# A change to a kernel

A Trainium2 kernel in raw Bass. Each change is traced through the code before it is run; then its result is given, and at the end why.

## The inputs

From the reference program:

~~~python
kernel_name = 'mk_decoder_postln_d1_seqx_r4_ea8e71'
~~~

The reference program's inputs, by name, type and shape:

~~~text
x: float32 [32, 256, 256]
ctx_1024: float32 [32, 256, 256]
mask_Bx1x1xS2_ik0: int32 [32, 1, 1, 256]
L0_attn_wq: float32 [256, 256]
L0_attn_wk: float32 [256, 256]
L0_attn_wv: float32 [256, 256]
L0_xattn_Wq: float32 [256, 256]
L0_xattn_bq: float32 [256]
L0_xattn_Wk: float32 [256, 256]
L0_xattn_bk: float32 [256]
L0_xattn_Wv: float32 [256, 256]
L0_xattn_bv: float32 [256]
L0_xattn_Wo: float32 [256, 256]
L0_xattn_bo: float32 [256]
L0_ffn_router_w: float32 [256, 8]
L0_ffn_router_b: float32 [8]
L0_ffn_w1: float32 [8, 256, 1024]
L0_ffn_b1: float32 [8, 1024]
L0_ffn_w2: float32 [8, 1024, 256]
L0_ffn_b2: float32 [8, 256]
~~~

## The kernel

This version passes the check below. Parts that the changes do not touch are left out, as marked.

~~~python
from contextlib import ExitStack
import numpy as np
import concourse.bass as bass
from concourse import mybir
F32 = mybir.dt.float32
BF16 = mybir.dt.bfloat16
U32 = mybir.dt.uint32
I32 = mybir.dt.int32
ALU = mybir.AluOpType
ACT = mybir.ActivationFunctionType
AX = mybir.AxisListType
P = 128
D = 256
H = 16
R = D // H
S = 256
T2 = S // P
KD = D // P
STRIP = 32
MASK_ROW, MAX_ROW = R, R + 1
SCORE_ROWS, SHIFT_ROWS = R + 1, R + 2
SCALE = 1.0 / 4.0
MASK_VALUE = -1.0e9 / SCALE
EPS = 1e-5
HG = 4
GROUPS_OF_4 = H // HG
DUOS = H // 2
S_BANKS, W_BANKS = 2, 4
SELF, CROSS = 0, 1
Q, K = 0, 1
E = 8
F = 1024
TOP = 2
TILES = 32 * T2
TOKENS = 32 * S
CAP = -(-32 * S * 5 // (E * 4))
ROWS = E * CAP
SKIP = 4 * ROWS
CT = 5
CHUNK = CT * P
CHUNKS = ROWS // CHUNK
HALF = CHUNK // 2
FT = F // P
GT = 8
GROUPS = TILES // GT
SPARE = CAP // P
ROW = D + 2
def s_bank(T, p):
    return p % S_BANKS
def shifted_head(p):
    return p ^ 2
class Steps:
    def __init__(self, sem, per):
        self.sem, self.per = sem, per
    def count(self, b, k=None):
        return b * self.per + (self.per if k is None else k)
    def due(self, b, k=None):
        value = self.count(b, k)
        return not isinstance(value, int) or value > 0
class Drams:
    def __init__(self):
        self.slots = self.sums = None
    def make(self, nc):
        self.slots = nc.dram_tensor("slot_rows_dram", (ROWS, ROW), F32).ap()
        self.sums = nc.dram_tensor("sums_dram", (TOKENS + SPARE * P, D), F32).ap()
DRAMS = Drams()
class Tally:
    def __init__(self):
        self.n = 0
    def one(self):
        self.n += 1
        return self.n
def attention(nc, x_rows, x_cols, ctx_cols, mask_cols, w_self, w_cross, biases, tables, router, x2_out,
# ... lines 74 to 76 left out
    with ctx:
        def sb(name, shape, dt=F32):
            return ctx.enter_context(nc.sbuf_tensor(name, shape, dt))
        def steps(name, per):
            return Steps(ctx.enter_context(nc.semaphore(name)), per)
        def both(name, per_self, per_cross=None):
            return [steps(name + "_self", per_self), steps(name + "_cross", per_cross or per_self)]
# ... lines 84 to 138 left out
        pick = sb("pick", [P, TOP, T2, E])
        chosen = sb("chosen", [P, T2, E], BF16)
        base = sb("base", [P, TOP, T2])
        carry = sb("carry", [P, E])
        pos = sb("pos", [P, T2, E])
        at_pos = sb("at_pos", [P, TOP, T2, E])
        own = sb("own", [P, TOP, T2])
        slot_f = sb("slot_f", [P, TOP, T2])
        beyond = sb("beyond", [P, TOP, T2])
        slot_u = sb("slot_u", [P, TOP, T2], U32)
        token = sb("token", [P, T2])
        expert = sb("expert", [P, E])
        count_i = sb("count_i", [P, SPARE], I32)
        token_i = sb("token_i", [P, T2], I32)
        expert_i = sb("expert_i", [P, E], I32)
        upto_f = sb("upto_f", [P, P])
        upto = sb("upto_b", [P, P], BF16)
        ones_b = sb("ones_b", [P, P], BF16)
        ps_s = ctx.enter_context(nc.psum_tensor("ps_s", [P, S_BANKS, T2, S], F32))
        ps_e = ctx.enter_context(nc.psum_tensor("ps_e", [P, 2, T2, S], F32))
        ps_w = ctx.enter_context(nc.psum_tensor("ps_w", [P, W_BANKS, 512], F32))
        load_w = steps("load_w", 16 * 16)
        src_in = both("src_in", 16)
        res_in = steps("res_in", 16)
        max_in = both("max_in", 2 * 4 * 16)
        x2_sent = steps("x2_sent", 16)
        consts = steps("consts", 9)
        masks = steps("masks", 4)
        zeroed = steps("zeroed", 2)
        tables_made = steps("tables_made", 6)
        top = steps("top", 5)
        grew = steps("grew", 1)
        shared = steps("shared", 2)
        chose = steps("chose", 4)
        count_mm = steps("count_mm", 1)
        count_ev = steps("count_ev", 2)
        slotted = steps("slotted", 8)
        owned = steps("owned", 1)
        rows_sent = steps("rows_sent", TOP)
        gone = steps("gone", 16 * TOP * T2)
        slots_zero = ctx.enter_context(nc.semaphore("slots_zero"))
        v_mm = both("v_mm", 1)
        v_ev = both("v_ev", 1)
        qk_mm = both("qk_mm", 2)
        qk_ev = both("qk_ev", 6, 2)
        pad = both("pad", 2, 5)
        tr_mm = both("tr_mm", 4)
        tr_ev = both("tr_ev", 4)
        s_mm = both("s_mm", DUOS)
        s_max = both("s_max", H)
        neg_mm = both("neg_mm", 2)
        neg_ev = both("neg_ev", 2)
        e_mm = both("e_mm", DUOS)
        e_exp = both("e_exp", H)
        pv_mm = both("pv_mm", H // HG)
        pv_ev = both("pv_ev", H // HG)
        o_mm = both("o_mm", 2)
        ln = both("ln", 12, 11)
        ln_r = both("ln_r", 2)
        col_mm = both("col_mm", 1)
        col_ev = both("col_ev", 1)
        proj_mm = steps("proj_mm", 1)
        x1b_made = steps("x1b_made", 1)
        x2T_mm = steps("x2T_mm", 1)
        x2T_ev = steps("x2T_ev", 1)
        r_mm = steps("r_mm", 1)
        r_ev = steps("r_ev", 1)
        fences = {e: ctx.enter_context(nc.semaphore("fence_" + e)) for e in ("pool", "dve")}
        loop_first = 4
        def slots_of(emit, eng):
            def step(i):
                emit(i, SELF, CROSS, i, i - 2)
                emit(i, CROSS, SELF, i - 1, i)
            last_full = NB - 2
            for i in range(loop_first):
                step(i)
            with eng.Fori(loop_first, last_full + 1) as i:
                step(i)
            for i in range(last_full + 1, NB + 3):
                step(i)
        def there(b):
            return not isinstance(b, int) or 0 <= b < NB
        def before(T, b):
            other = b - 2 if T == SELF else b + 1
            return min(other, NB - 1) if isinstance(other, int) else other
        def by_head(a, t):
            return a[:, t, :].rearrange("p (m r) -> p m r", r=R)
        def max_columns(X, p):
            g, j = divmod(p, HG)
            return smax[X][:, :].rearrange("p (f j g t) -> p f j g t", f=2, j=HG, g=2)[:, g // 2, j:j + 2, g % 2, :]
        at = [dict(out_rows=1, x2_columns=5, project=(1, 2, 5, 6), values=(3, 3), columns=4, route=7,
                   stack_k=7, stack_q=7),
              dict(out_rows=1, project=(1, 2, 3, 3), columns=3, values=(4, 5), count=4, project_out=5,
                   stack_k=6, stack_q=7)]
        MAX1, STACK_K1, STACK_Q1, MAX0 = 0, 0, 1, 4
        uses = []
        for X, Y, oX, oY in ((SELF, CROSS, 0, -2), (CROSS, SELF, -1, 0)):
            a = at[X]
            for m in range(DUOS):
                if m == 0:
                    uses.append(("pv", X, 3, oX - 1))
                elif m % 2 == 0:
                    uses.append(("pv", Y, m // 2 - 1, oY))
                if m == a["out_rows"]:
                    uses += [("out_rows", X, 0, oX - 1), ("out_rows", X, 1, oX - 1)]
                if m == MAX1:
                    uses.append(("max_rows", Y, 1, oY))
                if m == STACK_K1:
                    uses.append(("stack_k", X, 1, oX))
                if m == STACK_Q1:
                    uses.append(("stack_q", X, 1, oX))
                if m == a.get("x2_columns"):
                    uses.append(("x2_columns", CROSS, 0, -3))
                for n in (0, 2):
                    if m == a["project"][n]:
                        uses.append(("project", Y, n // 2, oY + 1))
                if m == a["columns"]:
                    uses.append(("columns", X, 0, oX - 1))
                if m == a["values"][0]:
                    uses.append(("values", X, 0, oX))
                if m == a.get("project_out"):
                    uses.append(("project_out", CROSS, 0, oX - 1))
                if m == MAX0:
                    uses.append(("max_rows", X, 0, oX))
                if m == a.get("count"):
                    uses.append(("count", CROSS, 0, -3))
                if m == a["stack_k"]:
                    uses.append(("stack_k", Y, 0, oY + 1))
                if m == a["stack_q"]:
                    uses.append(("stack_q", Y, 0, oY + 1))
                if m == a.get("route"):
                    uses.append(("route", CROSS, 0, -3))
        bank_of = {use[:3]: n % W_BANKS for n, use in enumerate(uses)}
        def bank(name, T, k=0):
            return bank_of[name, T, k]
        def work(name, T, k=0):
            return ps_w[:, bank(name, T, k), :]
        def reader(name, T, b, k=0):
            return {
                "pv": (pv_ev[T], b, k + 1), "out_rows": (ln[T], b, 2 + 2 * k), "values": (v_ev[T], b, 1),
                "columns": (col_ev[T], b, 1), "project_out": (ln[CROSS], b, 5), "x2_columns": (x2T_ev, b, 1),
                "route": (r_ev, b, 1), "count": (count_ev, b, 2),
                "project": (qk_ev[T], b, (k + 1) * qk_ev[T].per // T2), "max_rows": (neg_ev[T], b, k + 1),
                "stack_k": (tr_ev[T], b, 2 * k + 1), "stack_q": (tr_ev[T], b, 2 * k + 2),
            }[name]
        def readers_after(i):
            return {bank(name, T, k): reader(name, T, i + o, k) for name, T, k, o in uses}
        block = ctx.enter_context(nc.Block())
        def load_src(sp, T, b):
            cols = (x_cols, ctx_cols)[T]
            if isinstance(b, int) and b == 0:
                a = cols[0:1]
            else:
                a = cols[bass.ds(b, 1)]
            sp.dma_start(src[T][:, :, :], a.rearrange("b (k p) s -> p (b k) s", p=P)).then_inc(src_in[T].sem, 16)
        def load_res(sp, b):
            a = x_rows[0:1] if isinstance(b, int) and b == 0 else x_rows[bass.ds(b, 1)]
            sp.dma_start(x_res[:, :, :], a.rearrange("b (t p) d -> p (b t) d", p=P)).then_inc(res_in.sem, 16)
        @block.sync
        def _(sp):
            loads = [
                (wqk[SELF][:, :, :], w_self["qk"].rearrange("(k p) n -> p k n", p=P)),
                (src[SELF][:, :, :], None),
                (wv[SELF][:, :, :], w_self["v"].rearrange("(k p) n -> p k n", p=P)),
                (wqk[CROSS][:, :, 0:D], w_cross["q"].rearrange("(k p) n -> p k n", p=P)),
                (wqk[CROSS][:, :, D:2 * D], w_cross["k"].rearrange("(k p) n -> p k n", p=P)),
                (wv[CROSS][:, :, :], w_cross["v"].rearrange("(k p) n -> p k n", p=P)),
                (wo[:, :, :], w_cross["o"].rearrange("(k p) n -> p k n", p=P)),
                (rope_c[:, :, :], tables["cos"].rearrange("(t p) r -> p t r", p=P)),
                (rope_s[:, :, :], tables["sin"].rearrange("(t p) r -> p t r", p=P)),
                (ident[:, :], tables["ident"]),
                (mask_i[:, :], mask_cols),
                (rw[:, :, :], router["w"].rearrange("(k p) e -> p k e", p=P)),
                (rb[:, :], router["b"].partition_broadcast(P)),
                (bias_qk[:, 0:D], biases["q"].partition_broadcast(P)),
                (bias_qk[:, D:2 * D], biases["k"].partition_broadcast(P)),
                (bias_v[:, :], biases["v"].partition_broadcast(P)),
                (bias_o[:, :], biases["o"].partition_broadcast(P)),
            ]
            n = 0
            for dst, a in loads:
                if a is None:
                    load_src(sp, SELF, 0)
                else:
                    sp.dma_start(dst, a).then_inc(load_w.sem, 16)
# ... lines 324 to 332 left out
            def store_x2(b):
                sp.wait_ge(ln[CROSS].sem, ln[CROSS].count(b))
                if x2_sent.due(b - 1):
                    sp.wait_ge(x2_sent.sem, x2_sent.count(b - 1))
                sp.dma_start(DRAMS.sums[bass.ds(b * S, S), :].rearrange("(t p) d -> p t d", p=P),
                             x2[:, :, :]).then_inc(x2_sent.sem, 16)
            def place_maxima(T, b, half):
                sp.wait_ge(neg_ev[T].sem, neg_ev[T].count(b, half + 1))
                if max_in[T].due(b - 1):
                    sp.wait_ge(max_in[T].sem, max_in[T].count(b - 1))
                for j in range(HG):
                    row = STRIP * j + MAX_ROW
                    sp.dma_start(stack[T][row:row + 1, Q, 2 * half:2 * half + 2, :],
                                 nrows[T][half][4 * j:4 * j + 4, :]).then_inc(max_in[T].sem, 16)
# ... lines 347 to 364 left out
        def _(pe):
# ... lines 366 to 370 left out
            def take_bank(name, T, b, k=0):
                n = bank(name, T, k)
                if n in held:
                    steps_of, at_b, at_k = held[n]
                    pe.wait_ge(steps_of.sem, steps_of.count(at_b, at_k))
                held[n] = reader(name, T, b, k)
            def values(X, b, t):
                if t == 0:
                    pe.wait_ge(src_in[X].sem, src_in[X].count(b))
                    take_bank("values", X, b)
                for k in range(KD):
                    mm = nc.tensor.matmul(work("values", X)[:, t * D:(t + 1) * D], src[X][:, k, t * P:(t + 1) * P],
                                          wv[X][:, k, :], start=(k == 0), stop=(k == KD - 1))
                if t == T2 - 1:
                    mm.then_inc(v_mm[X].sem, 1)
            def project(Y, b, n):
                half, piece = divmod(n, 2)
                if piece == 0:
                    take_bank("project", Y, b, half)
                if n == 0:
                    pe.wait_ge(src_in[Y].sem, src_in[Y].count(b))
                out = work("project", Y, half)
                if Y == SELF:
                    mm = nc.tensor.matmul(out, src[SELF][:, piece, half * P:(half + 1) * P], wqk[SELF][:, piece, :],
# ... lines 395 to 405 left out
            def make_stack(name, Y, b, half):
                part = K if name == "stack_k" else Q
                if Y == CROSS and part == Q:
                    pe.wait_ge(qk_ev[CROSS].sem, qk_ev[CROSS].count(b))
# ... lines 410 to 419 left out
            def strip(h, rows):
                return slice(STRIP * (h % HG), STRIP * (h % HG) + rows)
# ... lines 422 to 462 left out
            def with_values(Y, b, g):
# ... lines 464 to 473 left out
                mm.then_inc(pv_mm[Y].sem, 1)
            def out_rows(X, b, t):
                pe.wait_ge(pv_ev[X].sem, pv_ev[X].count(b))
                take_bank("out_rows", X, b, t)
                for g in range(4):
                    mm = nc.tensor.transpose(work("out_rows", X, t)[:, g * P:(g + 1) * P], outT[X][:, g, t * P:(t + 1) * P], ident[:, :])
                mm.then_inc(o_mm[X].sem, 1)
            def columns(X, b):
                pe.wait_ge(ln[X].sem, ln[X].count(b, 12 if X == SELF else 4))
                take_bank("columns", X, b)
                rows = x1 if X == SELF else att2
                for k in range(KD):
                    for t in range(T2):
                        mm = nc.tensor.transpose(work("columns", X)[:, k * S + t * P:k * S + (t + 1) * P],
                                                 rows[:, t, k * P:(k + 1) * P], ident[:, :])
                mm.then_inc(col_mm[X].sem, 1)
            def project_out(b):
                pe.wait_ge(col_ev[CROSS].sem, col_ev[CROSS].count(b))
                take_bank("project_out", CROSS, b)
                for t in range(T2):
                    for k in range(KD):
                        mm = nc.tensor.matmul(work("project_out", CROSS)[:, t * D:(t + 1) * D],
                                              attT[:, k, t * P:(t + 1) * P], wo[:, k, :],
                                              start=(k == 0), stop=(k == KD - 1))
                mm.then_inc(proj_mm.sem, 1)
            def x2_columns(b):
                pe.wait_ge(ln[CROSS].sem, ln[CROSS].count(b))
                take_bank("x2_columns", CROSS, b)
                for k in range(KD):
                    for t in range(T2):
                        mm = nc.tensor.transpose(work("x2_columns", CROSS)[:, k * S + t * P:k * S + (t + 1) * P],
                                                 x2[:, t, k * P:(k + 1) * P], ident[:, :])
                mm.then_inc(x2T_mm.sem, 1)
            def route(b):
                pe.wait_ge(x2T_ev.sem, x2T_ev.count(b))
                take_bank("route", CROSS, b)
                for t in range(T2):
                    for k in range(KD):
                        mm = nc.tensor.matmul(work("route", CROSS)[:, t * 8:(t + 1) * 8], x2T[:, k, t * P:(t + 1) * P],
                                              rw[:, k, :], start=(k == 0), stop=(k == KD - 1))
                mm.then_inc(r_mm.sem, 1)
            def count(b):
                pe.wait_ge(chose.sem, chose.count(b, 3))
                take_bank("count", CROSS, b)
                out = work("count", CROSS)
                nc.tensor.matmul(out[:, 0:E], upto[:, :], chosen[:, 0, :], start=True, stop=True)
                nc.tensor.matmul(out[:, E:2 * E], upto[:, :], chosen[:, 1, :], start=True, stop=False)
                nc.tensor.matmul(out[:, E:2 * E], ones_b[:, :], chosen[:, 0, :], start=False, stop=True)
                nc.tensor.matmul(out[:, 2 * E:3 * E], ones_b[:, :], chosen[:, 0, :], start=True, stop=False)
                nc.tensor.matmul(out[:, 2 * E:3 * E], ones_b[:, :], chosen[:, 1, :], start=False, stop=True)\
                  .then_inc(count_mm.sem, 1)
            def max_rows(X, b, half):
                pe.wait_ge(s_max[X].sem, s_max[X].count(b, H // 2 * (half + 1)))
                take_bank("max_rows", X, b, half)
                nc.tensor.transpose(work("max_rows", X, half)[0:H, 0:P], smax[X][:, H * half:H * (half + 1)],
                                    ident[:, :]).then_inc(neg_mm[X].sem, 1)
            def emit(i, X, Y, bX, bY):
                if X == SELF and (not isinstance(i, int) or loop_first <= i < NB):
                    held.update(readers_after(i - 1))
                a = at[X]
                for m in range(DUOS):
                    duo(X, bX, Y, bY, m)
                    if m == 0 and there(bX - 1):
                        with_values(X, bX - 1, 3)
                    elif m > 0 and m % 2 == 0 and there(bY):
                        with_values(Y, bY, m // 2 - 1)
                    if there(bX - 1) and m == a["out_rows"]:
                        out_rows(X, bX - 1, 0)
                        out_rows(X, bX - 1, 1)
                    if there(bY) and m == MAX1:
                        max_rows(Y, bY, 1)
                    if there(bX) and m == STACK_K1:
                        make_stack("stack_k", X, bX, 1)
                    if there(bX) and m == STACK_Q1:
                        make_stack("stack_q", X, bX, 1)
                    if there(i - 3) and m == a.get("x2_columns"):
                        x2_columns(i - 3)
                    for n in range(4):
                        if there(bY + 1) and m == a["project"][n]:
                            project(Y, bY + 1, n)
                    if there(bX - 1) and m == a["columns"]:
                        columns(X, bX - 1)
                    for t in range(T2):
                        if there(bX) and m == a["values"][t]:
                            values(X, bX, t)
                    if there(bX - 1) and m == a.get("project_out"):
                        project_out(bX - 1)
                    if there(bX) and m == MAX0:
                        max_rows(X, bX, 0)
                    if there(i - 3) and m == a.get("count"):
                        count(i - 3)
                    if there(bY + 1) and m == a["stack_k"]:
                        make_stack("stack_k", Y, bY + 1, 0)
                    if there(bY + 1) and m == a["stack_q"]:
                        make_stack("stack_q", Y, bY + 1, 0)
                    if there(i - 3) and m == a.get("route"):
                        route(i - 3)
            for n in range(4):
                project(SELF, 0, n)
            make_stack("stack_k", SELF, 0, 0)
            make_stack("stack_q", SELF, 0, 0)
            slots_of(emit, pe)
        @block.scalar
        def _(act):
            def stack_columns(name, Y, b, half):
                part = K if name == "stack_k" else Q
                act.wait_ge(tr_mm[Y].sem, tr_mm[Y].count(b, 2 * half + (1 if part == K else 2)))
                if part == K and e_mm[Y].due(b - 1, 4 * half + 4):
                    act.wait_ge(e_mm[Y].sem, e_mm[Y].count(b - 1, 4 * half + 4))
                nc.scalar.copy(stack[Y][:, part, 2 * half:2 * half + 2, :],
                               work(name, Y, half).rearrange("p (g s) -> p g s", g=2)).then_inc(tr_ev[Y].sem, 1)
# ... lines 585 to 598 left out
            def out_columns(Y, b, g):
                act.wait_ge(pv_mm[Y].sem, pv_mm[Y].count(b, g + 1))
                if g == 0:
                    if o_mm[Y].due(b - 1):
                        act.wait_ge(o_mm[Y].sem, o_mm[Y].count(b - 1))
                nc.scalar.copy(outT[Y][:, g, :], work("pv", Y, g)[:, 0:S]).then_inc(pv_ev[Y].sem, 1)
            def max_rows(X, b, half):
                act.wait_ge(neg_mm[X].sem, neg_mm[X].count(b, half + 1))
                if max_in[X].due(b - 1):
                    act.wait_ge(max_in[X].sem, max_in[X].count(b - 1))
                nc.scalar.copy(nrows[X][half][:, :], work("max_rows", X, half)[0:H, 0:P]).then_inc(neg_ev[X].sem, 1)
            def columns(X, b):
                act.wait_ge(col_mm[X].sem, col_mm[X].count(b))
                if X == SELF:
                    if qk_mm[CROSS].due(b - 1):
                        act.wait_ge(qk_mm[CROSS].sem, qk_mm[CROSS].count(b - 1))
                else:
                    if proj_mm.due(b - 1):
                        act.wait_ge(proj_mm.sem, proj_mm.count(b - 1))
                nc.scalar.copy((x1T if X == SELF else attT)[:, :, :],
                               work("columns", X).rearrange("p (k s) -> p k s", k=KD)).then_inc(col_ev[X].sem, 1)
            def x2_columns(b):
                act.wait_ge(x2T_mm.sem, x2T_mm.count(b))
                if r_mm.due(b - 1):
                    act.wait_ge(r_mm.sem, r_mm.count(b - 1))
                nc.scalar.copy(x2T[:, :, :], work("x2_columns", CROSS).rearrange("p (k s) -> p k s", k=KD)).then_inc(x2T_ev.sem, 1)
            def gates(b):
                act.wait_ge(top.sem, top.count(b))
                if chose.due(b - 1):
                    act.wait_ge(chose.sem, chose.count(b - 1))
                nc.scalar.activation(grown[:, :, :], below[:, :, :], ACT.Exp).then_inc(grew.sem, 1)
            def rows_to_send(b):
                act.wait_ge(ln[CROSS].sem, ln[CROSS].count(b))
                if gone.due(b - 1):
                    act.wait_ge(gone.sem, gone.count(b - 1))
                for c in range(TOP):
                    nc.scalar.copy(send[:, c, :, 0:D], x2[:, :, :]).then_inc(rows_sent.sem, 1)
            def emit(i, X, Y, bX, bY):
                a = at[X]
                for m in range(DUOS):
                    if there(bY):
# ... lines 640 to 642 left out
                    elif m > 0 and m % 2 == 0 and there(bY):
                        out_columns(Y, bY, m // 2 - 1)
                    if there(bY) and m == MAX1:
                        max_rows(Y, bY, 1)
                    if there(bX) and m == STACK_K1:
                        stack_columns("stack_k", X, bX, 1)
                    if there(bX) and m == STACK_Q1:
                        stack_columns("stack_q", X, bX, 1)
                    if there(i - 3) and m == a.get("x2_columns"):
                        x2_columns(i - 3)
                    if there(bX - 1) and m == a["columns"]:
                        columns(X, bX - 1)
                    if there(bX) and m == MAX0:
                        max_rows(X, bX, 0)
                    if there(i - 3) and X == SELF and m == 5:
                        rows_to_send(i - 3)
                    if there(i - 3) and X == CROSS and m == 1:
                        gates(i - 3)
                    if there(bY + 1) and m == a["stack_k"]:
                        stack_columns("stack_k", Y, bY + 1, 0)
                    if there(bY + 1) and m == a["stack_q"]:
                        stack_columns("stack_q", Y, bY + 1, 0)
            stack_columns("stack_k", SELF, 0, 0)
            stack_columns("stack_q", SELF, 0, 0)
            slots_of(emit, act)
        @block.vector
        def _(dve):
# ... lines 670 to 691 left out
            def maxima(X, b, p):
                dve.wait_ge(s_mm[X].sem, s_mm[X].count(b, p // 2 + 1))
                if p % (H // 2) == 0:
                    if neg_mm[X].due(b - 1, p // (H // 2) + 1):
                        dve.wait_ge(neg_mm[X].sem, neg_mm[X].count(b - 1, p // (H // 2) + 1))
                nc.vector.tensor_reduce(max_columns(X, p), ps_s[:, :, :, :], AX.X, ALU.max)\
                  .then_inc(s_max[X].sem, 2)
            def values(X, b):
                dve.wait_ge(v_mm[X].sem, v_mm[X].count(b))
                if pv_mm[X].due(b - 1):
                    dve.wait_ge(pv_mm[X].sem, pv_mm[X].count(b - 1))
                rows = work("values", X).rearrange("p (t h r) -> p t h r", t=T2, h=H)
                if X == SELF:
                    nc.vector.tensor_copy(val[X][:, :, :, 0:R], rows).then_inc(v_ev[X].sem, 1)
                else:
                    bias = bias_v[:, :].rearrange("p (h r) -> p h r", h=H).unsqueeze(1).to_broadcast([P, T2, H, R])
                    nc.vector.tensor_tensor(val[X][:, :, :, 0:R], rows, bias, ALU.add).then_inc(v_ev[X].sem, 1)
            def cross_part(b, half):
                part = (K, Q)[half]
                dve.wait_ge(qk_mm[CROSS].sem, qk_mm[CROSS].count(b, half + 1))
                rows = work("project", CROSS, half).rearrange("p (t h r) -> p t h r", t=T2, h=H)
                bias = bias_qk[:, part * D:(part + 1) * D].rearrange("p (h r) -> p h r", h=H).unsqueeze(1)\
                    .to_broadcast([P, T2, H, R])
                if part == K:
                    if pad[CROSS].due(b - 1):
                        dve.wait_ge(pad[CROSS].sem, pad[CROSS].count(b - 1))
                    out = keys[:, :, :].rearrange("p t (h r) -> p t h r", h=H)
                else:
                    if tr_mm[CROSS].due(b - 1):
                        dve.wait_ge(tr_mm[CROSS].sem, tr_mm[CROSS].count(b - 1))
                    out = padded[CROSS][:, :, Q, :, 0:R]
                nc.vector.tensor_tensor(out, rows, bias, ALU.add).then_inc(qk_ev[CROSS].sem, 1)
            def turn(b, t):
                dve.wait_ge(qk_mm[SELF].sem, qk_mm[SELF].count(b, t + 1))
                if pad[SELF].due(b - 1):
                    dve.wait_ge(pad[SELF].sem, pad[SELF].count(b - 1))
                pairs = work("project", SELF, t).rearrange("p (h c r) -> p h c r", c=2, r=R // 2)
                cos = rope_c[:, t, :].unsqueeze(1).to_broadcast([P, 2 * 2 * H, R // 2])
                sin = rope_s[:, t, :].unsqueeze(1).to_broadcast([P, 2 * H, R // 2])
                nc.vector.tensor_tensor(qk[:, t, :].rearrange("p (m r) -> p m r", r=R // 2),
                                        work("project", SELF, t).rearrange("p (m r) -> p m r", r=R // 2), cos, ALU.mult)\
                  .then_inc(qk_ev[SELF].sem, 1)
                turned = rot[:, t, :].rearrange("p (h c r) -> p h c r", c=2, r=R // 2)
                nc.vector.scalar_tensor_tensor(turned[:, :, 0, :], pairs[:, :, 1, :], -1.0, sin, ALU.mult, ALU.mult)\
                  .then_inc(qk_ev[SELF].sem, 1)
                nc.vector.tensor_tensor(turned[:, :, 1, :], pairs[:, :, 0, :], sin, ALU.mult).then_inc(qk_ev[SELF].sem, 1)
            def mean_and_variance(X, b, done, rows, st):
                s = ln[X]
                dve.wait_ge(s.sem, s.count(b, done))
                for t in range(T2):
                    nc.vector.bn_stats(st[:, t, :], rows[:, t, :]).then_inc(s.sem, 1)
                dve.wait_ge(s.sem, s.count(b, done + 2))
                dve.sem_inc(fences["dve"])
                for t in range(T2):
                    nc.vector.bn_aggr(mv[X][:, t, :], st[:, t, :]).then_inc(s.sem, 1)
            def normalise(X, b, rows, out):
                s = ln[X]
                dve.wait_ge(ln_r[X].sem, ln_r[X].count(b))
                for t in range(T2):
                    nc.vector.tensor_scalar(out[:, t, :], rows[:, t, :], mv[X][:, t, 0:1], rstd[X][:, t:t + 1],
                                            ALU.subtract, ALU.mult).then_inc(s.sem, 1)
            def divide(X, b, t):
                s, dst = ln[X], (att, att2)[X]
                dve.wait_ge(o_mm[X].sem, o_mm[X].count(b, t + 1))
                heads = work("out_rows", X, t).rearrange("p (h r) -> p h r", h=H)
                if t == 0:
                    if col_mm[X].due(b - 1):
                        dve.wait_ge(col_mm[X].sem, col_mm[X].count(b - 1))
                    if s.due(b - 1):
                        dve.wait_ge(s.sem, s.count(b - 1))
                    if ln[1 - X].due(before(X, b)):
                        dve.wait_ge(ln[1 - X].sem, ln[1 - X].count(before(X, b), 4))
                nc.vector.reciprocal(rden[:, t, :], heads[:, :, R]).then_inc(s.sem, 1)
                dve.wait_ge(s.sem, s.count(b, 2 * t + 1))
                nc.vector.tensor_tensor(dst[:, t, :].rearrange("p (h r) -> p h r", h=H), heads[:, :, 0:R],
                                        rden[:, t, :].unsqueeze(2).to_broadcast([P, H, R]), ALU.mult)\
                  .then_inc(s.sem, 1)
            def first_norm(b):
                dve.wait_ge(res_in.sem, res_in.count(b))
                dve.wait_ge(ln[SELF].sem, ln[SELF].count(b, 4))
                for t in range(T2):
                    nc.vector.tensor_tensor(y[:, t, :], att[:, t, :], x_res[:, t, :], ALU.add).then_inc(ln[SELF].sem, 1)
                mean_and_variance(SELF, b, 6, y, stats)
            def first_normed(b):
                if col_mm[SELF].due(b - 1):
                    dve.wait_ge(col_mm[SELF].sem, col_mm[SELF].count(b - 1))
                if x1b_made.due(b - 1):
                    dve.wait_ge(x1b_made.sem, x1b_made.count(b - 1))
                normalise(SELF, b, y, x1)
            def second_norm(b):
                dve.wait_ge(proj_mm.sem, proj_mm.count(b))
                dve.wait_ge(x1b_made.sem, x1b_made.count(b))
                nc.vector.tensor_tensor(y2[:, :, :].rearrange("p t d -> p (t d)"), work("project_out", CROSS),
                                        x1b[:, :, :].rearrange("p t d -> p (t d)"), ALU.add).then_inc(ln[CROSS].sem, 1)
                mean_and_variance(CROSS, b, 5, y2, stats2)
            def second_normed(b):
                if x2_sent.due(b - 1):
                    dve.wait_ge(x2_sent.sem, x2_sent.count(b - 1))
                if x2T_mm.due(b - 1):
                    dve.wait_ge(x2T_mm.sem, x2T_mm.count(b - 1))
                if rows_sent.due(b - 1):
                    dve.wait_ge(rows_sent.sem, rows_sent.count(b - 1))
                normalise(CROSS, b, y2, x2)
            def routing_logits(b):
                dve.wait_ge(r_mm.sem, r_mm.count(b))
                if chose.due(b - 1):
                    dve.wait_ge(chose.sem, chose.count(b - 1))
                nc.vector.tensor_tensor(lg[:, :, :], work("route", CROSS)[:, 0:T2 * E].rearrange("p (t e) -> p t e", e=E),
                                        rb[:, :].unsqueeze(1).to_broadcast([P, T2, E]), ALU.add).then_inc(r_ev.sem, 1)
                dve.wait_ge(r_ev.sem, r_ev.count(b))
                dve.sem_inc(fences["dve"])
                for t in range(T2):
                    nc.vector.max(best[:, t, :], lg[:, t, :]).then_inc(top.sem, 1)
                dve.wait_ge(top.sem, top.count(b, 2))
                dve.sem_inc(fences["dve"])
                for t in range(T2):
                    nc.vector.max_index(which[:, t, :], best[:, t, :], lg[:, t, :]).then_inc(top.sem, 1)
                nc.vector.tensor_tensor(below[:, :, :], best[:, :, :], best[:, :, 0:1].to_broadcast([P, T2, E]),
                                        ALU.subtract).then_inc(top.sem, 1)
            def shares(b):
                dve.wait_ge(grew.sem, grew.count(b))
                if chose.due(b - 1):
                    dve.wait_ge(chose.sem, chose.count(b - 1))
                nc.vector.tensor_reduce(total[:, :], grown[:, :, :], AX.X, ALU.add).then_inc(shared.sem, 1)
                dve.wait_ge(shared.sem, shared.count(b, 1))
                nc.vector.reciprocal(share[:, :], total[:, :]).then_inc(shared.sem, 1)
            def choose(b):
                dve.wait_ge(shared.sem, shared.count(b))
                if slotted.due(b - 1):
                    dve.wait_ge(slotted.sem, slotted.count(b - 1))
                    dve.wait_ge(count_mm.sem, count_mm.count(b - 1))
                dve.wait_ge(top.sem, top.count(b))
                nc.vector.tensor_tensor(pick[:, :, :, :].rearrange("p c t e -> p t c e"),
                                        expert[:, :].unsqueeze(1).unsqueeze(1).to_broadcast([P, T2, TOP, E]),
                                        which[:, :, 0:TOP].unsqueeze(3).to_broadcast([P, T2, TOP, E]), ALU.is_equal)\
                  .then_inc(chose.sem, 1)
                nc.vector.tensor_tensor(gate[:, :, :], grown[:, :, 0:TOP].rearrange("p t c -> p c t"),
                                        share[:, :].unsqueeze(1).to_broadcast([P, TOP, T2]), ALU.mult)\
                  .then_inc(chose.sem, 1)
                dve.wait_ge(chose.sem, chose.count(b, 1))
                nc.vector.tensor_tensor(chosen[:, :, :], pick[:, 0, :, :], pick[:, 1, :, :], ALU.add)\
                  .then_inc(chose.sem, 1)
                nc.vector.tensor_scalar(base[:, :, :], which[:, :, 0:TOP].rearrange("p t c -> p c t"), float(CAP), None,
                                        ALU.mult).then_inc(chose.sem, 1)
            def positions(b):
                dve.wait_ge(count_mm.sem, count_mm.count(b))
                if slotted.due(b - 1):
                    dve.wait_ge(slotted.sem, slotted.count(b - 1))
                    dve.wait_ge(count_ev.sem, count_ev.count(b - 1))
                ps = work("count", CROSS)
                nc.vector.scalar_tensor_tensor(pos[:, :, :], ps[:, 0:T2 * E].rearrange("p (t e) -> p t e", e=E), -1.0,
                                               carry[:, :].unsqueeze(1).to_broadcast([P, T2, E]), ALU.add, ALU.add)\
                  .then_inc(count_ev.sem, 1)
                dve.wait_ge(count_ev.sem, count_ev.count(b, 1))
                nc.vector.tensor_tensor(carry[:, :], carry[:, :], ps[:, T2 * E:(T2 + 1) * E], ALU.add)\
                  .then_inc(count_ev.sem, 1)
            def own_positions(b):
                dve.wait_ge(slotted.sem, slotted.count(b, 1))
                nc.vector.tensor_reduce(own[:, :, :], at_pos[:, :, :, :], AX.X, ALU.add).then_inc(owned.sem, 1)
            def emit(i, X, Y, bX, bY):
                for p in range(H):
                    if there(bX) and p % 2 == 0:
                        maxima(X, bX, p)
                    if X == SELF:
                        if there(bX - 1) and p in (3, 4):
                            divide(SELF, bX - 1, p - 3)
                        if there(bX - 1) and p == 5:
                            first_norm(bX - 1)
                        if there(bX - 1) and p == 7:
                            first_normed(bX - 1)
                        if there(bY + 1) and p == 6:
                            cross_part(bY + 1, 0)
                        if there(bX) and p == 9:
                            values(SELF, bX)
                        if there(bY + 1) and p == 14:
                            cross_part(bY + 1, 1)
                    else:
                        if there(i - 3) and p == 1:
                            routing_logits(i - 3)
                        if there(bX - 1) and p in (3, 4):
                            divide(CROSS, bX - 1, p - 3)
                        if there(bY + 1) and p == 5:
                            turn(bY + 1, 0)
                        if there(i - 3) and p == 6:
                            shares(i - 3)
                            choose(i - 3)
                        if there(bY + 1) and p == 8:
                            turn(bY + 1, 1)
                        if there(i - 3) and p == 10:
                            positions(i - 3)
                        if there(bX) and p == 11:
                            values(CROSS, bX)
                        if there(bX - 1) and p == 12:
                            second_norm(bX - 1)
                        if there(bX - 1) and p == 14:
                            second_normed(bX - 1)
                        if there(i - 3) and p == 15:
                            own_positions(i - 3)
            turn(0, 0)
            turn(0, 1)
            slots_of(emit, dve)
        @block.gpsimd
        def _(pool):
            def ready():
                pool.sem_inc(fences["pool"])
            def turned_parts(b):
                if tr_mm[SELF].due(b - 1):
                    pool.wait_ge(tr_mm[SELF].sem, tr_mm[SELF].count(b - 1))
                for t in range(T2):
                    pool.wait_ge(qk_ev[SELF].sem, qk_ev[SELF].count(b, 3 * (t + 1)))
                    ready()
                    nc.gpsimd.tensor_tensor(padded[SELF][:, t, :, :, 0:R].rearrange("p c h r -> p (c h) r"),
                                            by_head(qk, t), by_head(rot, t), ALU.add).then_inc(pad[SELF].sem, 1)
            def masked_keys(b):
                s = pad[CROSS]
                if tr_mm[CROSS].due(b - 1):
                    pool.wait_ge(tr_mm[CROSS].sem, tr_mm[CROSS].count(b - 1))
                ready()
                nc.gpsimd.tensor_copy(mask_now[:, :, :], mask_all[:, bass.ds(b, 1), :, :]
                                      .rearrange("p b t m -> p (b t) m")).then_inc(s.sem, 1)
                pool.wait_ge(s.sem, s.count(b, 1))
                ready()
                for t in range(T2):
                    nc.gpsimd.tensor_copy(padded[CROSS][:, t, K, :, MASK_ROW],
                                          mask_now[:, t, 1:2].to_broadcast([P, H])).then_inc(s.sem, 1)
                pool.wait_ge(qk_ev[CROSS].sem, qk_ev[CROSS].count(b, 1))
                ready()
                for t in range(T2):
                    nc.gpsimd.tensor_scalar(padded[CROSS][:, t, K, :, 0:R], by_head(keys, t), mask_now[:, t, 0:1],
                                            None, ALU.mult).then_inc(s.sem, 1)
            def inverse_deviation(X, b):
                pool.wait_ge(ln[X].sem, ln[X].count(b, 10 if X == SELF else 9))
                ready()
                nc.gpsimd.tensor_scalar(veps[X][:, :], mv[X][:, :, 1], EPS, None, ALU.add).then_inc(ln_r[X].sem, 1)
                pool.wait_ge(ln_r[X].sem, ln_r[X].count(b, 1))
                ready()
                nc.gpsimd.tensor_tensor(rstd[X][:, :], veps[X][:, :], minus_half[:, :], ALU.pow).then_inc(ln_r[X].sem, 1)
            def residual_with_bias(b):
                pool.wait_ge(ln[SELF].sem, ln[SELF].count(b))
                if ln[CROSS].due(b - 1, 5):
                    pool.wait_ge(ln[CROSS].sem, ln[CROSS].count(b - 1, 5))
                ready()
                nc.gpsimd.tensor_tensor(x1b[:, :, :], x1[:, :, :], bias_o[:, :].unsqueeze(1).to_broadcast([P, T2, D]),
                                        ALU.add).then_inc(x1b_made.sem, 1)
            def tables_for_routing():
                t = tables_made
                nc.gpsimd.iota(count_i[:, :], [[P, SPARE]], base=TOKENS, channel_multiplier=1).then_inc(t.sem, 1)
                nc.gpsimd.iota(token_i[:, :], [[P, T2]], base=0, channel_multiplier=1)
                nc.gpsimd.iota(expert_i[:, :], [[1, E]], base=0, channel_multiplier=0)
                nc.gpsimd.memset(upto_f[:, :], 1.0).then_inc(t.sem, 1)
                pool.wait_ge(t.sem, t.count(0, 2))
                pool.wait_ge(zeroed.sem, zeroed.count(0, 1))
                ready()
                nc.gpsimd.tensor_copy(fill[:, :, D], count_i[:, :]).then_inc(zeroed.sem, 1)
                nc.gpsimd.tensor_copy(token[:, :], token_i[:, :]).then_inc(t.sem, 1)
                nc.gpsimd.tensor_copy(expert[:, :], expert_i[:, :]).then_inc(t.sem, 1)
                nc.gpsimd.affine_select(upto_f[:, :], upto_f[:, :], [[1, P]], ALU.is_ge, 0.0, base=0,
                                        channel_multiplier=-1).then_inc(t.sem, 1)
                pool.wait_ge(t.sem, t.count(0, 5))
                ready()
                nc.gpsimd.tensor_copy(upto[:, :], upto_f[:, :]).then_inc(t.sem, 1)
            def spread_positions(b):
                s = slotted
                pool.wait_ge(count_ev.sem, count_ev.count(b, 1))
                if owned.due(b - 1):
                    pool.wait_ge(owned.sem, owned.count(b - 1))
                ready()
                for c in range(TOP):
                    op = nc.gpsimd.tensor_tensor(at_pos[:, c, :, :], pick[:, c, :, :], pos[:, :, :], ALU.mult)
                op.then_inc(s.sem, 1)
                if gone.due(b - 1):
                    pool.wait_ge(gone.sem, gone.count(b - 1))
                pool.wait_ge(chose.sem, chose.count(b))
                ready()
                nc.gpsimd.tensor_copy(send[:, :, :, D + 1], gate[:, :, :]).then_inc(s.sem, 1)
                nc.gpsimd.tensor_copy(send[:, :, :, D], token[:, :].unsqueeze(1).to_broadcast([P, TOP, T2]))\
                  .then_inc(s.sem, 1)
            def place(b):
                s = slotted
# ... lines 971 to 1021 left out
def routing(nc, logits, tables, slot_s, slot_g, weight):
    return
def in_pairs(eng, n, emit):
    emit(0, 0)
    emit(1, 1)
    with eng.Fori(1, n // 2 - 1) as i:
        emit(i * 2, 0)
        emit(i * 2 + 1, 1)
    emit(n - 2, 0)
    emit(n - 1, 1)
class Turns:
    def __init__(self, sems, per):
        self.sems, self.per = sems, per
    def count(self, q, parity):
        return q * (self.per // 2) + (self.per - parity * (self.per // 2))
    def due(self, q):
        return not isinstance(q, int) or q >= 0
def dispatch(nc, x2_dram, slots, slot_s):
    return
def experts(nc, slots, results, ident_dram, w1, b1, w2, b2):
    per_expert = CAP // CHUNK
    with ExitStack() as ctx:
        def sb(name, shape, dt=F32):
            return ctx.enter_context(nc.sbuf_tensor(name, shape, dt))
        def sem(name):
            return ctx.enter_context(nc.semaphore(name))
# ... lines 1048 to 1058 left out
        ps_t = ctx.enter_context(nc.psum_tensor("m_ps_t", [P, 2, 512], F32))
        ps_h = ctx.enter_context(nc.psum_tensor("m_ps_h", [P, 4, 512], F32))
        ps_o = ctx.enter_context(nc.psum_tensor("m_ps_o", [P, 2, 512], F32))
# ... lines 1062 to 1075 left out
        def turns(eng, emit):
            def four(i):
                for u in range(4):
                    emit(i * 4 + u, i * 2 + u // per_expert, u % 2, u // per_expert)
            four(0)
            with eng.Fori(1, CHUNKS // 4 - 1) as i:
                four(i)
            four(CHUNKS // 4 - 1)
# ... lines 1084 to 1163 left out
            def emit(q, e, u, pe_):
                hidden(q, u, pe_, e)
                if not isinstance(q, int) or q + 1 < CHUNKS:
                    to_columns(q + 1, 1 - u)
                output(q, pe_)
# ... lines 1169 to 1185 left out
        def _(dve):
            def columns(q, u):
                for c in range(CT):
                    dve.wait_ge(t_mm.sem, t_mm.count(q, c + 1))
# ... lines 1190 to 1199 left out
            def emit(q, e, u, pe_):
                if not isinstance(q, int) or q + 1 < CHUNKS:
                    columns(q + 1, 1 - u)
                if u == 0:
                    dve.wait_ge(w_in.sems[pe_], w_in.count(e, pe_))
                dve.wait_ge(noted.sem, noted.count(q))
                for c in range(CT):
# ... lines 1207 to 1210 left out
                    nc.vector.tensor_scalar(res[:, u, c, :], res[:, u, c, :], gate_of[:, u, c:c + 1], None, ALU.mult)\
                      .then_inc(o_done.sem, 1)
            columns(0, 0)
            turns(dve, emit)
def combine(nc, x2_dram, results, slot_g, weight, out):
    with ExitStack() as ctx:
        def sb(name, shape, dt=F32):
            return ctx.enter_context(nc.sbuf_tensor(name, shape, dt))
        def sem(name):
            return ctx.enter_context(nc.semaphore(name))
# ... lines 1221 to 1233 left out
        block = ctx.enter_context(nc.Block())
        out_rows = out.rearrange("b s d -> (b s) d")
        @block.sync
        def _(sp):
            def load(q, u):
                if normed.due(q - 2):
                    sp.wait_ge(normed.sem, normed.count(q - 2))
                sp.dma_start(rows[:, u, :, :], DRAMS.sums[bass.ds(q * (GT * P), GT * P), :]
                             .rearrange("(g p) d -> p g d", p=P)).then_inc(come.sems[u], 16)
            in_pairs(sp, GROUPS, load)
        @block.scalar
        def _(act):
            def store(q, u):
                act.wait_ge(normed.sem, normed.count(q))
                if sent.due(q - 2):
                    act.wait_ge(sent.sems[u], sent.count(q - 2, u))
                act.dma_start(out_rows[bass.ds(q * (GT * P), GT * P), :].rearrange("(g p) d -> p g d", p=P),
                              done[:, u, :, :]).then_inc(sent.sems[u], 16)
            in_pairs(act, GROUPS, store)
            for u in range(2):
                act.wait_ge(sent.sems[u], sent.count(GROUPS - 2 + u, u))
        @block.gpsimd
        def _(pool):
            pool.memset(minus_half[:, :], -0.5).then_inc(const, 1)
            def inverse_deviation(q, u):
                pool.wait_ge(normed.sem, normed.count(q, 2 * GT))
                pool.wait_ge(const, 1)
                pool.sem_inc(fences[0])
                nc.gpsimd.tensor_scalar(veps[:, u, :], mv[:, u, :, 1], EPS, None, ALU.add).then_inc(inv.sem, 1)
                pool.wait_ge(inv.sem, inv.count(q, 1))
                pool.sem_inc(fences[0])
                nc.gpsimd.tensor_tensor(rstd[:, u, :], veps[:, u, :], minus_half[:, :], ALU.pow).then_inc(inv.sem, 1)
            in_pairs(pool, GROUPS, inverse_deviation)
        @block.vector
        def _(dve):
            def moments(q, u):
                dve.wait_ge(come.sems[u], come.count(q, u))
                for g in range(GT):
                    nc.vector.bn_stats(stats[:, u, g, :], rows[:, u, g, :]).then_inc(normed.sem, 1)
                dve.wait_ge(normed.sem, normed.count(q, GT))
                dve.sem_inc(fences[1])
                for g in range(GT):
                    nc.vector.bn_aggr(mv[:, u, g, :], stats[:, u, g, :]).then_inc(normed.sem, 1)
            def emit(q, u):
                moments(q, u)
                dve.wait_ge(inv.sem, inv.count(q))
                if sent.due(q - 2):
                    dve.wait_ge(sent.sems[u], sent.count(q - 2, u))
                for g in range(GT):
                    nc.vector.tensor_scalar(done[:, u, g, :], rows[:, u, g, :], mv[:, u, g, 0:1], rstd[:, u, g:g + 1],
                                            ALU.subtract, ALU.mult).then_inc(normed.sem, 1)
            in_pairs(dve, GROUPS, emit)
def rope_tables():
    inverse = (1.0 / 10000.0 ** (np.arange(0, R, 2, dtype=np.float32) / np.float32(R))).astype(np.float32)
    angle = np.outer(np.arange(S, dtype=np.float32), inverse).astype(np.float32)
    return np.cos(angle), np.sin(angle)
def program(nc, a, out):
    NB = 32
    x2_dram = nc.dram_tensor("x2_dram", (NB, S, D), F32).ap()
    slots = nc.dram_tensor("slots_dram", (ROWS, D), F32).ap()
    results = nc.dram_tensor("results_dram", (ROWS, D), F32).ap()
    x2_rows = x2_dram.rearrange("b s d -> (b s) d")
    with ExitStack() as ctx:
        slot_s = ctx.enter_context(nc.sbuf_tensor("slot_s", [P, TOP, TILES], U32))
        slot_g = ctx.enter_context(nc.sbuf_tensor("slot_g", [P, TOP, TILES], U32))
        weight = ctx.enter_context(nc.sbuf_tensor("weight", [P, TOP, TILES], F32))
        logits = ctx.enter_context(nc.sbuf_tensor("logits", [P, NB, T2, E], F32))
# ... lines 1301 to 1309 left out
def kernel(**inputs):
    from concourse import bacc
    from concourse.bass_utils import run_bass_kernel_spmd
    def array(name):
        return np.asarray(inputs[name])
    def halves(w):
        return w.reshape(H, R // 2, 2, D).transpose(0, 2, 1, 3).reshape(D, D)
# ... lines 1317 to 1347 left out
    for name, value in arrays.items():
        value = np.ascontiguousarray(value)
        given[f"in_{name}"] = value
        a[name] = nc.dram_tensor(f"in_{name}", value.shape, mybir.dt.from_np(value.dtype), kind="ExternalInput").ap()
    out = nc.dram_tensor("out_0", (32, S, D), F32, kind="ExternalOutput").ap()
# ... lines 1353 to 1356 left out
~~~

## The check

Each version is built for the chip and then run in the instruction-level simulator with its race detector on. The run must end, and the outputs must be finite and agree with the reference within bounds. A version can fail by a data race, a semaphore race, a deadlock, NaN or inf, wrong values, a read of memory that it has not written, or a refusal by the build. The simulator fills memory that was never written with NaN and refuses most reads of bytes that still belong to an earlier tile.

## Change 1, to the kernel above

~~~diff
--- before.py
+++ after.py
@@ -226,11 +226,11 @@
         def max_columns(X, p):
             g, j = divmod(p, HG)
             return smax[X][:, :].rearrange("p (f j g t) -> p f j g t", f=2, j=HG, g=2)[:, g // 2, j:j + 2, g % 2, :]
-        at = [dict(out_rows=1, x2_columns=5, project=(1, 2, 5, 6), values=(3, 3), columns=4, route=7,
+        at = [dict(out_rows=1, x2_columns=3, project=(1, 1, 5, 5), values=(3, 3), columns=4, route=7,
                    stack_k=7, stack_q=7),
-              dict(out_rows=1, project=(1, 2, 3, 3), columns=3, values=(4, 5), count=4, project_out=5,
-                   stack_k=6, stack_q=7)]
-        MAX1, STACK_K1, STACK_Q1, MAX0 = 0, 0, 1, 4
+              dict(out_rows=1, project=(1, 1, 3, 3), columns=3, values=(5, 5), count=5, project_out=5,
+                   stack_k=7, stack_q=7)]
+        MAX1, STACK_K1, STACK_Q1, MAX0 = 1, 1, 1, 5
         uses = []
         for X, Y, oX, oY in ((SELF, CROSS, 0, -2), (CROSS, SELF, -1, 0)):
             a = at[X]
@@ -863,7 +863,7 @@
                             cross_part(bY + 1, 0)
                         if there(bX) and p == 9:
                             values(SELF, bX)
-                        if there(bY + 1) and p == 14:
+                        if there(bY + 1) and p == 13:
                             cross_part(bY + 1, 1)
                     else:
                         if there(i - 3) and p == 1:
@@ -877,7 +877,7 @@
                             choose(i - 3)
                         if there(bY + 1) and p == 8:
                             turn(bY + 1, 1)
-                        if there(i - 3) and p == 10:
+                        if there(i - 3) and p == 12:
                             positions(i - 3)
                         if there(bX) and p == 11:
                             values(CROSS, bX)
~~~

### Trace

1. The diff, hunk by hunk.
 - `at[SELF]`: `x2_columns` 5→3; `project` (1,2,5,6)→(1,1,5,5). This moves PE and ACT order, and `ps_w` banks through `uses`.
 - `at[CROSS]`: `project` (1,2,3,3)→(1,1,3,3), `values` (4,5)→(5,5), `count` 4→5, `stack_k` 6→7.
 - `MAX1` 0→1, `STACK_K1` 0→1, `MAX0` 4→5, for both halves.
 - DVE: `cross_part(bY + 1, 1)` p 14→13, `positions` p 10→12.
 No shape, tile or semaphore total changes.

2. Does `uses` still list the order in which PE emits? Within one m both go pv, out_rows, MAX1, K1, Q1, x2_columns, project, columns, values, project_out, MAX0, count, stack_k, stack_q, route. They agree. Each half has 18 uses, so 36 in all, and 36 % 4 = 0, so banks repeat every step.

3. New numbering, SELF half: 0 pv3 (m0); 1 and 2 out_rows 0 and 1, 3 max_rows CROSS 1, 4 stack_k1, 5 stack_q1, 6 project CROSS 0 (all m1); 7 pv CROSS 0 (m2); 8 x2_columns, 9 values (m3); 10 pv1, 11 columns (m4); 12 project CROSS 1, 13 max_rows SELF 0 (m5); 14 pv2 (m6); 15, 16 stacks, 17 route (m7).
 CROSS half: 18 pv3 (m0); 19, 20 out_rows, 21 max_rows SELF 1, 22, 23 stacks, 24 project SELF 0 (m1); 25 pv0 (m2); 26 project SELF 1, 27 columns (m3); 28 pv1 (m4); 29 values, 30 project_out, 31 max_rows CROSS 0, 32 count (m5); 33 pv2 (m6); 34, 35 stacks (m7).

4. Do the moved producers still precede their consumers? Both pieces of project CROSS 0 are at m1 and `cross_part(…, 0)` is at p 6, so that closes. Project CROSS 1 is at m5, after columns SELF at m4, and its reader at p 13 follows `maxima` of duo 6; that closes. `count` at m5 and `positions` at p 12 agree, since `choose` at p 6 feeds `chosen`. `MAX0` at m5 needs `s_max` 8, which duos 0 to 3 give.

5. Can use 5 wait for use 1 inside m1? Use 1's reader is `divide(SELF, …, 0)` at p 3, after `maxima` at p 2. That needs duo 1, which PE emits at the head of m1. PE can go on.

6. Can use 6 wait for use 2 inside m1? Both are on bank 2. `take_bank` does `pe.wait_ge(steps_of.sem, steps_of.count(at_b, at_k))`, and the reader of out_rows with k=1 is `(ln[T], b, 2 + 2 * k)`, so `ln` count 4. At i=1: X=SELF, bX=1, bX-1=0, bY+1=0. PE at m1 emits out_rows(SELF,0,0) and (SELF,0,1), then stacks, then `project(CROSS, 0, 0)`, which waits for `ln[SELF]` ≥ 4.
 The fourth increment is the multiply of `divide(SELF, 0, 1)` at p 4. In DVE `emit`, `maxima(X, bX, p)` stands before the divide at the same p. At p 4 it waits for `s_mm[SELF].count(1, 3)` = 8 + 3 = 11.

7. Who raises `s_mm[SELF]` to 11? By i=1, m1, PE has called `duo` for m = 0..7 of batch 0 and m = 0, 1 of batch 1, which is 10. The eleventh comes from `duo(…, 2)`, behind the blocked `project`. `duo` is left out; could it run a duo ahead? One duo fills `ps_s`, since `maxima` reduces `ps_s[:, :, :, :]` and adds 2. The next half's stack half 0 is made at m7, after `duo` 7, so scores for its duo 0 cannot be issued in the preceding call. Nothing printed suggests looking ahead.

8. Was this pair apart before? Formerly m0 held pv3, max_rows, stack_k1, so out_rows 1 was use 4, and use 8 (values, m3) took its bank. Duo 2 is issued by then, so the wait could be met. Moving `MAX1` and `STACK_K1` behind out_rows closes the circle.

9. Does the CROSS half repeat it? Use 20 is out_rows CROSS 1 and use 24 is project SELF 0, both bank 0 and both at m1. The reader is the divide at p 4 again, so the same circle stands there.

10. Could DVE reach the divide another way? The Trainium skill's tensor engine page gives VectorE a strict FIFO queue, and `maxima` is preceded by a `wait_ge` in the same stream. The divide stays behind it.

11. Weighing: PE waits for a divide that DVE runs only after a `maxima` whose scores PE has not issued. This is met at i=1 on every schedule, before any output. The only reserve is the unprinted body of `duo`. The forecast is a deadlock.

Verdict before the run: it deadlocks (chance of passing: 6 in 100).

### Result

The version deadlocked.

~~~text
DeadlockException: Deadlock detected!
simulate(): machine quiescent with 6 timeline(s) still parked — deadlock:
  Core 0: PE waits for DVE, DVE waits for PE.
  The program has branches, so an instruction said to be still to come may never run.
  Core 0: PE is stuck at I-562 (EventSemaphore, just before kernel.py:401): ln_self (Sem154) is 2 and must be >= 4. DVE I-3907 (Reciprocal, kernel.py:764) would add 1, but comes 2 instructions after I-3904, where DVE is stuck; 69 more instructions would add to it.
  Core 0: DVE is stuck at I-3904 (EventSemaphore, just before kernel.py:697): s_mm_self (Sem136) is 10 and must be >= 11. PE I-571 (Matmult, kernel.py:449) would add 1, but comes 8 instructions after I-562, where PE is stuck; 37 more instructions would add to it.
  Core 0: ACT is stuck at I-3007 (TensorCopy, kernel.py:618): col_mm_self (Sem158) is 0 and must be >= 1. PE I-594 (Matmult, kernel.py:487) would add 1, but comes 27 instructions after I-562, where PE is stuck; 5 more instructions would add to it.
  Core 0: SP is stuck at I-94 (DMACopy, kernel.py:296): ln_self (Sem154) is 2 and must be >= 6. DVE I-3907 (Reciprocal, kernel.py:764) would add 1, but comes 2 instructions after I-3904, where DVE is stuck; 69 more instructions would add to it.
  Core 0: PL is stuck at I-4901 (EventSemaphore, just before kernel.py:925): ln_self (Sem154) is 2 and must be >= 10. DVE I-3907 (Reciprocal, kernel.py:764) would add 1, but comes 2 instructions after I-3904, where DVE is stuck; 69 more instructions would add to it.
~~~

## Why change 1 failed

Another version passed the same check. Against the failing version:

~~~diff
--- before.py
+++ after.py
@@ -853,8 +853,9 @@
                     if there(bX) and p % 2 == 0:
                         maxima(X, bX, p)
                     if X == SELF:
-                        if there(bX - 1) and p in (3, 4):
-                            divide(SELF, bX - 1, p - 3)
+                        if there(bX - 1) and p == 3:
+                            divide(SELF, bX - 1, 0)
+                            divide(SELF, bX - 1, 1)
                         if there(bX - 1) and p == 5:
                             first_norm(bX - 1)
                         if there(bX - 1) and p == 7:
@@ -868,8 +869,9 @@
                     else:
                         if there(i - 3) and p == 1:
                             routing_logits(i - 3)
-                        if there(bX - 1) and p in (3, 4):
-                            divide(CROSS, bX - 1, p - 3)
+                        if there(bX - 1) and p == 3:
+                            divide(CROSS, bX - 1, 0)
+                            divide(CROSS, bX - 1, 1)
                         if there(bY + 1) and p == 5:
                             turn(bY + 1, 0)
                         if there(i - 3) and p == 6:
~~~

The change puts `MAX1` and `STACK_K1` at m 1, so the SELF half's uses begin pv, `out_rows` 0 and 1, `max_rows`, two stacks, `project` CROSS 0. The second `out_rows` is use 2 and `project` is use 6: both bank 2, both at m 1. `take_bank` therefore makes PE wait for that bank's reader, `(ln[T], b, 2 + 2 * k)`, which is `ln_self` at 4.

At i=1 the message shows `ln_self` at 2. Divide 0 at p 3 gave those two. Divide 1 stands at p 4, behind `maxima` for p 4, which needs `s_mm_self` 8 + 3 = 11. PE has issued 8 + 2 = 10 duos; the eleventh comes after the blocked `project` (I-571 after I-562). ACT, SP and Pool starve behind this pair.

Deciding rule, from the code: a bank's reader must not stand behind work that its own waiter has yet to issue. The repair moves `divide(SELF, bX - 1, 1)` to p 3, ahead of that `maxima`, so `ln_self` reaches 4 after only duo 1. This cures the cycle. The CROSS half has the same circle (uses 20 and 24, bank 0; not run), and its divide moves too.

A chip would hang as well: these are real semaphore waits, and the Trainium skill's tensor engine page gives VectorE a strict FIFO queue.

The trace in hindsight. Step 6 decided it, with step 7 closing the circle: the predicted needs, `ln[SELF]` 4 and `s_mm[SELF]` 11 against 10 duos, are the values in the message. The use lists recount to 18 per half, 36 in all.

Step 7 rested on the left-out body of `duo`; its argument that `duo` does not run ahead was an inference, and the message settles it with `s_mm_self` at 10 and I-571 eight instructions after I-562. Step 9's CROSS circle was not run to; it fits the code, and the passing version removes it by moving that divide to p 3 as well. Step 5's finding is borne out: `ln_self` reached 2.

To carry over. When uses of rotating PSUM banks are moved together on the issuing engine, renumber the banks and check, for each reuse, that the reader of the previous use does not stand in its own queue behind a wait for work the issuing engine emits only after the reuse.
